# A change to a kernel

A Trainium2 kernel in raw Bass. Each change is traced through the code before it is run; then its result is given, and at the end why.

## The inputs

From the reference program:

~~~python
kernel_name = 'mk_gnn_resnorm_d2_gnn_r8_a1c2d4'
~~~

The reference program's inputs, by name, type and shape:

~~~text
x: float32 [6250, 128]
src: int32 [106250]
dst: int32 [106250]
edge_attr_128: float32 [106250, 128]
L0_gnn_W: float32 [256, 384]
L0_gnn_b: float32 [256]
L0_gnn_gamma: float32 [256]
L0_gnn_beta: float32 [256]
L1_gnn_W1: float32 [128, 64]
L1_gnn_b1: float32 [64]
L1_gnn_W2: float32 [64, 128]
L1_gnn_b2: float32 [128]
L1_gnn_gamma: float32 [128]
L1_gnn_beta: float32 [128]
~~~

## The kernel

This version passes the check below. Parts that the changes do not touch are left out, as marked.

~~~python
from contextlib import ExitStack
import concourse.bass as bass
from concourse import mybir
ALU = mybir.AluOpType
ACT = mybir.ActivationFunctionType
AX_X = mybir.AxisListType.X
F32 = mybir.dt.float32
BF16 = mybir.dt.bfloat16
I32 = mybir.dt.int32
I16 = mybir.dt.int16
F16 = mybir.dt.float16
PE_ENGINE = mybir.EngineType.PE
# ... lines 13 to 15 left out
P = 128
N_NODES, N_EDGES, H = 6250, 106250, 128
Z = 2 * H
BLOCKS = -(-N_NODES // P)
ROWS = BLOCKS * P
LAST = N_NODES - (BLOCKS - 1) * P
T_IN = N_EDGES // P
TAIL = N_EDGES - P * T_IN
T_ALL = T_IN + 1
G_IN = 10
N_GROUPS_IN = T_IN // G_IN
G = 8
SLOTS = -(-((N_EDGES + 2 * -(-BLOCKS // 2) * P) // P) // (2 * G)) * (2 * G)
N_GROUPS = SLOTS // G
HALF = SLOTS // 2
REC = H + 2
BN_EPS = 1e-5
LN_EPS = 1e-5
# ... lines 34 to 40 stand in the diff
    if not isinstance(value, int) or value > 0:
        eng.wait_ge(semaphore, value)
def settle(eng, turns):
    eng.sem_inc(turns, 1)
def groups(eng, front, back, n, slots, lag=1, head=None):
    def turn(g, s, use):
        if not isinstance(g, int) or g < n:
            front(g, s, use)
        if back is not None and not (isinstance(g, int) and g < lag):
            back(g - lag, (s - lag) % slots, use if s >= lag else use - 1)
    head = head or 2 * slots
# ... lines 52 to 56 left out
    if back is not None:
        for g in range(n, n + lag):
            turn(g, g % slots, g // slots + 1)
def build(nc, x, src, dst, edge, W, bias, gamma0, beta0, W1, b1, W2, b2, gamma1, beta1, out):
    ctx = ExitStack()
    with ctx:
        def sb(name, shape, dt):
            return ctx.enter_context(nc.sbuf_tensor(name, shape, dt))
        def sem(name):
            return ctx.enter_context(nc.semaphore(name))
        rec_rows = nc.dram_tensor("rec_d", ((SLOTS + BLOCKS) * P, REC), F32).ap()
# ... lines 68 to 74 stand in the diff
        ident = sb("ident", [P, P], F32)
        identb = sb("identb", [P, P], BF16)
        ones = sb("ones", [P, P], F32)
# ... lines 78 to 84 stand in the diff
        row0 = sb("row0", [P, P], F32)
        blk_row = sb("blk_row", [1, 3, P * 7], I32)
        srcloc = sb("srcloc", [P, SLOTS], F32)
        l1_loc = sb("l1_loc", [P, SLOTS], F32)
        l1_idx = sb("l1_idx", [P, SLOTS], I32)
        weT = sb("weT", [P, Z], F32)
        stat = sb("stat", [P, 16], F32)
        bn_s = stat[:, 0:2]
        bn_t = stat[:, 2:4]
        ARENA = 39560
        arena = sb("arena", [P, ARENA], F32)
# ... lines 96 to 98 left out
        def tmp(shape, dt):
            n = 1
            for s in shape:
                n *= s
            words = n if dt in (F32, I32) else -(-n // 2)
            v = arena[:, cursor[0]:cursor[0] + words]
            cursor[0] += words
            assert cursor[0] <= ARENA, cursor[0]
            if dt != F32:
                v = v.bitcast(dt)
                if dt in (BF16, I16, F16):
                    v = v[:, 0:n]
            if len(shape) == 2:
                v = v.rearrange("p (a b) -> p a b", a=shape[0])
            elif len(shape) == 3:
                v = v.rearrange("p (a b c) -> p a b c", a=shape[0], b=shape[1])
            return v
# ... lines 116 to 120 left out
        BIG = float(2 ** 17 + 1)
        FILLED = 7
        IN_SLOTS = 3
        src_i = tmp([T_PAD], I32)
        dst_i = tmp([T_PAD], I32)
        loc1 = tmp([T_PAD], F32)
        row_i = tmp([T_PAD], I32)
# ... lines 128 to 141 left out
        t_int = tile_f.bitcast(I32)
        PADS = SLOTS - T_ALL
        pad_rows = arena[:, ARENA - PADS * REC:ARENA]
        HB, HK = BLOCKS * G_IN, KEYS * G_IN
        hot_s = tmp([4, HB], BF16)
        hot_c = tmp([2, HK], BF16)
        hot_d = tmp([HK], BF16)
        upto_d = tmp([HK], BF16)
        not_first = tmp([HK], BF16)
        blkrep = tmp([HK], F16)
        tribig = tmp([P], BF16)
        onesb = tmp([P], BF16)
        minus = tmp([P], BF16)
        onesh = tmp([P], F16)
# ... lines 156 to 167 stand in the diff
        list_at = cursor[0]
        hot_tile = tmp([HOTS, SLOTS], F16)
        upto_s = tmp([3, HB], BF16)
        l_words = arena[:, list_at:list_at + 3 * SLOTS]
        assert list_at + 3 * SLOTS <= cursor[0]
        e_buf = tmp([IN_SLOTS, G_IN, REC], F32)
        e_idx = tmp([IN_SLOTS, G_IN], I32)
        t_buf = tmp([REC], F32)
        keep_at = cursor[0]
        PADS_FREE = BLOCKS - 2 - -(-PADS * REC * 2 // (3 * Z))
        fresh(early_at)
        off_lane = tmp([HOTS, P], F16)
        hot_lane = tmp([HOTS, 2, P], F16)
        fresh(keep_at)
        assert cursor[0] <= APARTS_AT, (cursor[0], APARTS_AT)
# ... lines 183 to 188 stand in the diff
        s_wt, s_we, s_xt, s_xe = sem("w_transposed"), sem("w_copied"), sem("x_transposed"), sem("x_copied")
        s_ab, s_bc = sem("ab_product"), sem("b_copied")
        s_p = [sem(f"a_part{i}") for i in range(3)]
        s_m = [sem(f"a_less_part{i}") for i in range(2)]
        s_bst = [sem(f"b_stored{i}") for i in range(2)]
        s_hs, s_cs = sem("src_hot_to_count"), sem("src_counted")
        s_hr, s_rg, s_rd, s_run = sem("src_hot"), sem("src_ranks"), sem("src_ranks_read"), sem("src_before")
        s_row = sem("rows_known")
        s_hc, s_cd = sem("dst_hot_to_count"), sem("dst_counted")
        s_hd, s_rgd, s_card = sem("dst_hot"), sem("dst_ranks"), sem("dst_places")
        s_blank = sem("table_blanked")
# ... lines 200 to 215 left out
        def zero_last_tiles(eng, kind, blocks, there):
            for b0 in range(blocks.start, blocks.stop, 13):
                n = min(13, blocks.stop - b0)
                _, last = nc.values_load_multi_w_load_instructions(
                    last_tile[0:1, b0:b0 + n], engines=[kind], min_val=0, max_val=SLOTS - 1,
                    skip_runtime_bounds_check_because="the tiles of a block end at or before the last slot")
                for k in range(n):
                    eng.dma_start(rec_d[:, bass.ds(last[k], 1), :], zeros.unsqueeze(1)).then_inc(there, 16)
# ... lines 224 to 228 left out
        with nc.Block() as block:
            @block.sync
            def _(sp):
# ... lines 232 to 236 left out
                sp.dma_start(bias_bc, bias.rearrange("(a n) -> a n", a=1).broadcast_to([P, Z])).then_inc(s_w, 16)
                sp.wait_ge(s_pz, 2)
                sp.dma_start(rec_d[:, T_ALL:SLOTS, :].rearrange("p t r -> p (t r)"), pad_rows).then_inc(s_tail0, 16)
                sp.dma_start(x_sb[:, 0:BLOCKS - 1, :], x[0:(BLOCKS - 1) * P, :].rearrange("(b p) f -> p b f", p=P)).then_inc(s_x, 16)
                sp.dma_start(x_sb[0:LAST, BLOCKS - 1, :], x[(BLOCKS - 1) * P:N_NODES, :]).then_inc(s_x, 16)
                def load(g, s):
                    sp.dma_start(e_buf[:, s, :, 0:H], edge_in[:, bass.ds(g * G_IN, G_IN), :]).then_inc(s_el[s], 16)
                for s in range(IN_SLOTS):
                    load(s, s)
                sp.dma_start(t_buf[0:TAIL, 0:H], edge[P * T_IN:N_EDGES, :]).then_inc(s_tl, 16)
                sp.wait_ge(s_tail0, 16)
                sp.wait_ge(s_last, 1)
# ... lines 249 to 254 stand in the diff
                        settle(sp, s_sp_turn)
                        load(IN_SLOTS * it + s, s)
# ... lines 257 to 263 stand in the diff
                sp.dma_start(blk_row[0:1, :, :], blk_d.rearrange("a p c -> a (p c)").unsqueeze(0)).then_inc(s_blkd, 16)
                sp.wait_ge(s_blkd, 32)
            @block.gpsimd
            def _(pool):
# ... lines 268 to 273 stand in the diff
                nc.gpsimd.memset(ident[:], 0.0).then_inc(s_const, 1)
                nc.gpsimd.memset(ones[:], 1.0).then_inc(s_const, 1)
                nc.gpsimd.memset(onesb, 1.0).then_inc(s_const, 1)
# ... lines 277 to 283 stand in the diff
                                        pattern=[[-1, P]], channel_multiplier=1).then_inc(s_const, 1)
                nc.gpsimd.affine_select(out=tri[:], in_=ones[:], compare_op=ALU.is_gt, fill=0.0, base=0,
                                        pattern=[[1, P]], channel_multiplier=-1).then_inc(s_const, 1)
                nc.gpsimd.affine_select(out=row0[:], in_=ones[:], compare_op=ALU.is_equal, fill=0.0, base=0,
                                        pattern=[[0, P]], channel_multiplier=1).then_inc(s_const, 1)
                for ramp, first in ((iota256[:], 1), (iota1b[:], 1), (iota1h[:], 1), (iota_t[:, :, 0:TILE_RUN], 0)):
                    nc.gpsimd.iota(ramp, [[1, ramp.shape[1]]] if len(ramp.shape) == 2 else [[ramp.shape[2], ramp.shape[1]], [1, ramp.shape[2]]],
                                   base=first, channel_multiplier=0, allow_small_or_imprecise_dtypes=True).then_inc(s_const, 1)
                nc.gpsimd.iota(tile_id, [[1, 7]], base=0, channel_multiplier=7, allow_small_or_imprecise_dtypes=True).then_inc(s_const, 1)
                pool.wait_ge(s_const, N_CONST + 1)
                nc.gpsimd.tensor_copy(identb[:], ident[:]).then_inc(s_const, 1)
                pool.wait_ge(s_const, N_CONST + 2)
                def scatter(it1, s):
                    pool.wait_ge(s_el[s], it1 * 16)
                    pool.wait_ge(s_er[s], it1 * 3)
                    settle(pool, s_turn)
                    for k in range(G_IN):
                        nc.gpsimd.indirect_dma_start(rec_rows, bass.IndirectOffsetOnAxis(e_idx[:, s, k:k + 1], 0),
# ... lines 302 to 313 left out
                nc.gpsimd.indirect_dma_start(rec_rows, bass.IndirectOffsetOnAxis(row_i[0:TAIL, T_IN:T_ALL], 0),
# ... lines 315 to 318 left out
            @block.scalar
            def _(act):
                act.wait_ge(s_wt, 1)
                nc.scalar.activation(wabT, bank(4), ACT.Copy).then_inc(s_we, 1)
                nc.scalar.activation(weT[:], bank(5)[:, 0:Z], ACT.Copy).then_inc(s_we, 1)
                def xt(b):
                    act.wait_ge(s_xt, b + 1)
                    if b >= 2:
                        act.wait_ge(s_ab, b - 1)
                    nc.scalar.activation(xT[:, b % 2, :], x_bank(b), ACT.Copy).then_inc(s_xe, 1)
# ... lines 329 to 335 stand in the diff
                    nc.scalar.activation(aparts[:, b, 0, :], bank(4 + b % 2)[:, 0:Z], ACT.Copy).then_inc(s_p[0], 1)
                    act.wait_ge(s_m[0], b + 1)
                    nc.scalar.activation(aparts[:, b, 1, :], bank(4 + b % 2)[:, 0:Z], ACT.Copy).then_inc(s_p[1], 1)
                    if b + 1 < BLOCKS:
                        xt(b + 1)
                    act.wait_ge(s_m[1], b + 1)
                    nc.scalar.activation(aparts[:, b, 2, :], bank(4 + b % 2)[:, 0:Z], ACT.Copy).then_inc(s_p[2], 1)
                    act.wait_ge(s_bc, b + 1)
                    act.dma_start(b_tab[b * P:(b + 1) * P, :], b_f[:, b % 2, :]).then_inc(s_bst[b % 2], 16)
                def fill(g, s, used):
# ... lines 346 to 349 left out
                    nc.scalar.activation(e_buf[:, s, :, H:H + 1].bitcast(I32).rearrange("p g a -> p (g a)"), dst_i[:, cols], ACT.Copy).then_inc(s_er[s], 1)
# ... lines 351 to 355 left out
                act.wait_ge(s_zero, 2)
# ... lines 357 to 368 left out
                nc.scalar.activation(t_buf[:, H:H + 1].bitcast(I32), dst_i[:, T_IN:T_ALL], ACT.Copy).then_inc(s_tr, 1)
# ... lines 370 to 410 left out
            def _(dve):
                n = [0]
                def after(ins):
                    n[0] += 1
                    ins.then_inc(s_kc, 1)
                    dve.wait_ge(s_kc, n[0])
                def hot(dest, hi, b):
                    n = dest.shape[1]
                    return nc.vector.tensor_tensor(by_col(dest), hi[:, bass.ds(b * G_IN, G_IN)].unsqueeze(1).broadcast_to([P, n // G_IN, G_IN]),
                                                   by_col(blkrep[:, 0:n]), ALU.is_equal)
                def sum_columns(dest, hots):
                    return nc.vector.tensor_tensor_scan(dest, not_first[:, 0:dest.shape[1]], hots, 0.0, ALU.mult, ALU.add)
                def block_tiles(counted, n):
# ... lines 424 to 426 left out
                    after(nc.vector.tensor_scalar(tiles[:, 0:n], tnum[:, 0:n], 1.0, None, ALU.max))
                    after(nc.vector.tensor_tensor_scan(tend[:, 0:n], tiles[:, 0:n], tiles[:, 0:n], 0.0, ALU.add, ALU.bypass))
                    after(nc.vector.tensor_tensor(tstart[:, 0:n], tend[:, 0:n], tiles[:, 0:n], ALU.subtract))
                def blocks_of(ids, found, n):
                    for c in range(7):
                        last = nc.vector.tensor_scalar(tcmp[:, c, 0:n], tend[:, 0:n], ids[:, c:c + 1], None, ALU.is_le)
                    after(last)
                    after(nc.vector.tensor_reduce(found, tcmp[:, :, 0:n], op=ALU.add, axis=AX_X))
                    after(nc.vector.tensor_scalar(found, found, float(n - 1), None, ALU.min))
                def tile_blocks():
# ... lines 437 to 450 stand in the diff
                    after(nc.vector.tensor_copy(tile_id4, tile_i))
                    blocks_of(tile_id4, blkf4, BLOCKS)
                    nc.vector.tensor_tensor(blki[:, 2, :], blkf, blkf4, ALU.subtract).then_inc(s_blk, 1)
                def key(hi, ids):
                    after(nc.vector.tensor_scalar(t_int, ids, 7, None, ALU.logical_shift_right))
# ... lines 456 to 462 stand in the diff
                for b in range(NB):
                    if b >= 4:
                        dve.wait_ge(s_cs, b - 3)
                    hot(hot_s[:, b % 4, :], hi_s, b).then_inc(s_hs, 1)
                    if b == 0:
                        after(nc.vector.scalar_tensor_tensor(tri[:], ident[:], BIG, tri[:], ALU.mult, ALU.add))
                        nc.vector.tensor_scalar(tribig, tri[:], -1.0, None, ALU.add).then_inc(s_tri, 1)
                        nc.vector.tensor_scalar(minus, ident[:], -1.0, None, ALU.mult).then_inc(s_tri, 1)
                after(nc.vector.tensor_scalar(t_int, src_i, P - 1, None, ALU.bitwise_and))
                after(nc.vector.tensor_scalar(loc1, t_int, 1.0, None, ALU.add))
                dve.wait_ge(s_cs, NB)
                block_tiles(COUNT_S, BLOCKS)
                after(nc.vector.tensor_scalar(total[:, 0:BLOCKS], tend[:, 0:BLOCKS], -1.0, 0.0, ALU.add, ALU.max))
# ... lines 476 to 488 left out
                after(nc.vector.tensor_scalar(v_a, src_i, float(EARLY_BLOCKS * P), float(PAIRS), ALU.is_ge, ALU.mult))
                after(nc.vector.tensor_tensor(hi_d, t_int, v_a, ALU.add))
                for b in range(NB):
# ... lines 492 to 504 left out
                    nc.vector.tensor_scalar(l_i, p_i, P - 1, None, ALU.bitwise_and)
                    after(nc.vector.tensor_scalar(k_i, p_i, 7, None, ALU.logical_shift_right))
                    nc.vector.scalar_tensor_tensor(row_i[:, b * G_IN:(b + 1) * G_IN], l_i, float(SLOTS), k_i, ALU.mult, ALU.add).then_inc(s_row, 1)
                tile_blocks()
                windows()
                after(nc.vector.tensor_scalar(early_src, tend[:, EARLY_BLOCKS - 1:EARLY_BLOCKS], float(EARLY_TILES), None, ALU.is_le))
                dve.wait_ge(s_cd, NB)
                block_tiles(COUNT_D, KEYS)
# ... lines 513 to 520 left out
                after(nc.vector.tensor_scalar(t_int, src_i, 3, None, ALU.bitwise_and))
                after(nc.vector.tensor_scalar(v_b, t_int, 512.0, 1.0, ALU.mult, ALU.add))
                after(nc.vector.tensor_scalar(t_int, dst_i, 2 * P - 1, None, ALU.bitwise_and))
                after(nc.vector.tensor_tensor(v_b, v_b, t_int, ALU.add))
                dve.sem_inc(s_val, 1)
                def hots(t, s, used):
                    if used is not None:
                        dve.wait_ge(s_list, used)
                    nc.vector.tensor_scalar(hot_tile[:, s, :].rearrange("p (a b) -> p a b", b=TILE_RUN), iota_t[:, :, 0:TILE_RUN],
                                            tile_f[:, bass.ds(t, 1)], None, ALU.is_equal).then_inc(s_hot, 1)
                def places(b):
# ... lines 532 to 537 left out
                    nc.vector.tensor_scalar(l_i, p_i, P - 1, None, ALU.bitwise_and)
# ... lines 539 to 554 left out
                    next_hot(it)
                    dve.wait_ge(s_card, 5 * it)
                    for k in range(G_IN):
                        hots((it - 1) * G_IN + k, k % HOTS, it * G_IN + (k + 1 - HOTS - G_IN))
                    places(it)
                dve.wait_ge(s_card, 5 * NB)
                for k in range(G_IN):
                    hots((NB - 1) * G_IN + k, k % HOTS, (NB - 1) * G_IN + k + 1 - HOTS)
                dve.wait_ge(s_list, T_PAD)
                both = psum[:, 4:8, 0:HALF]
                l_a, l_b, l_c = l_words[:, 0:SLOTS], l_words[:, SLOTS:2 * SLOTS].bitcast(I32), l_words[:, 2 * SLOTS:3 * SLOTS].bitcast(I32)
# ... lines 566 to 575 stand in the diff
                pe.wait_ge(s_const, 10)
                for h in range(2):
                    for part, dest in ((0, bank(4)[:, h * P:(h + 1) * P]), (1, bank(4)[:, Z + h * P:Z + (h + 1) * P]),
                                       (2, bank(5)[:, h * P:(h + 1) * P])):
                        last = nc.tensor.transpose(dest, w_sb[:, h, part * H:(part + 1) * H], ident[:])
                last.then_inc(s_wt, 1)
                def transpose(b):
                    if b >= 2:
                        pe.wait_ge(s_xe, b - 1)
                    nc.tensor.transpose(x_bank(b), x_sb[:, b, :], ident[:]).then_inc(s_xt, 1)
                def product(b):
# ... lines 587 to 621 left out
                def before(region, run):
                    return nc.tensor.matmul(region, onesh, run.unsqueeze(2).broadcast_to([P, run.shape[1], G_IN]),
# ... lines 624 to 669 left out
        Y_GROUPS = SLOTS // YG
        rec = tmp([YS, YG, REC], F32)
# ... lines 672 to 688 left out
        def piece(j):
            at = (j + 1) % CS * CG
            return slice(at, at + CG)
# ... lines 692 to 700 left out
        with nc.Block() as block:
            @block.sync
            def _(sp):
# ... lines 704 to 706 left out
                def load(g, s, use):
                    wait(sp, s_bg[s], (use - 1) * (16 * YG))
                    settle(sp, s_sp_turn)
                    for done in (s_sl, s_oh, s_et):
                        wait(sp, done, g - 3)
                        settle(sp, s_sp_turn)
# ... lines 713 to 720 left out
            def _(pool):
                def gather(g, s, use):
                    wait(pool, s_rl[s], use * 16)
                    wait(pool, s_za, 2 * g - 6)
                    settle(pool, s_turn)
                    for k in range(YG):
                        nc.gpsimd.indirect_dma_start(bg[:, s, k, :], None, b_tab,
                                                     bass.IndirectOffsetOnAxis(rec[:, s, k, H:H + 1].bitcast(I32), 0)).then_inc(s_bg[s], 16)
# ... lines 729 to 732 left out
            def _(dve):
                def hots(g, s, use):
                    wait(dve, s_rl[s], use * 16)
                    wait(dve, s_oht, g - 3)
                    for k in range(YG):
                        last = nc.vector.tensor_scalar(hot[:, s, k, :], iota1b[:], rec[:, s, k, H + 1:H + 2], None, ALU.is_equal)
# ... lines 739 to 755 left out
                def after(ins):
                    n[0] += 1
                    ins.then_inc(s_fc, 1)
                    dve.wait_ge(s_fc, n[0])
# ... lines 760 to 799 left out
            def _(pe):
# ... lines 801 to 811 left out
                def product(g, s, use):
                    _, blocks = nc.values_load_multi_w_load_instructions(
                        blk_row[0:1, 0, bass.ds(g * YG, YG)], engines=[PE_ENGINE], min_val=0, max_val=BLOCKS - 1,
# ... lines 815 to 843 left out
        x_ring = tmp([2, G, H + 1], F32)
# ... lines 845 to 853 left out
        PAUSE = EARLY_TILES // (CG * YG) // CS + 1
        assert EARLY_TILES == (PAUSE * CS - 1) * CG * YG
# ... lines 856 to 880 left out
        xb = tmp([2, G, H + 1], F32)
        gi = tmp([4, G], I32)
        agg1 = tmp([2 * PAIRS, H + 1], F32)
        enh = tmp([BLOCKS, H], F32)
        scr0 = enh
        x1b = tmp([BLOCKS, H], F32)
        hT = tmp([2, 512], F32)
        w1s = tmp([64], F32)
        b1s = tmp([1], F32)
        junk_a, junk_d = tmp([4, H], F32), tmp([4, H], F32)
        w2_mean = tmp([1], F32)
        fresh(BLOCKS * H)
# ... lines 893 to 899 stand in the diff
        BY_ACT = [range(16, 24), range(41, BLOCKS)]
        def span(blocks):
            return slice(blocks.start, blocks.stop)
        class Norm:
            def __init__(self, tag, parts):
                self.total, self.less_mean, self.squares, self.deviation, self.root, self.less_scaled, self.six, self.two = parts
                self.dve = sem(f"{tag}_dve_stats")
                self.act = sem(f"{tag}_act_deviation")
                self.inverted = sem(f"{tag}_inverse")
            def dve_stats(self, i, y):
# ... lines 910 to 955 left out
        x1e = flat[:, 0:EARLY_BLOCKS * (H + 1)].rearrange("p (b f) -> p b f", f=H + 1)
        x_ring2 = flat[:, 0:2 * G * (H + 1)].rearrange("p (s k f) -> p s k f", s=2, k=G)
        XS = 4
        def ring_slot(s):
            return x_ring[:, s, :, :] if s < 2 else x_ring2[:, s - 2, :, :]
        def ring_half(i):
            return x_ring if i == 0 else x_ring2
        rest = flat[:, EARLY_BLOCKS * (H + 1):]
        six = rest[:, 0:EARLY_BLOCKS * 6].rearrange("p (b f) -> p b f", f=6)
        two = rest[:, EARLY_BLOCKS * 6:EARLY_BLOCKS * 8].rearrange("p (b f) -> p b f", f=2)
        ve, re, te = (rest[:, EARLY_BLOCKS * i:EARLY_BLOCKS * (i + 1)] for i in (8, 9, 10))
        s_ek, s_x1e = sem("early_chain"), sem("early_x1")
        s_xe = [sem(f"x1_gathered{i}") for i in range(XS)]
        s_be = [sem(f"early_stored{i}") for i in range(2)]
        EARLY_IN = [len(range(i, EARLY, XS)) * (16 * G) for i in range(XS)]
        s_wl = sem("w12_loaded")
        hotg = flat[:, BLOCKS * H - 4 * G * P:].rearrange("p (s k n) -> p s k n", s=2, k=G)
# ... lines 973 to 980 left out
        DIRECT = N_GROUPS - EARLY
        ROUNDS = EARLY // 2
        RING = 6
        assert 4 * HEAD >= 2 * len(CH) + 1 and EARLY % 2 == 0 and DIRECT >= 4 * ROUNDS and 6 * G % RING == 0
        def first_tile(kind, n):
            return n * G if kind == "early" else n * G + EARLY * G
        def turns(eng, step):
# ... lines 988 to 999 left out
            for j, n in enumerate(range(4 * ROUNDS, DIRECT)):
                step(6 * ROUNDS + j, j, "direct", n, n % XS, n // XS + 1, before)
                before = (6 * ROUNDS + j, j, "direct", n)
        with nc.Block() as block:
            @block.sync
            def _(sp):
                def load(c, j, it):
                    if isinstance(c, int) and c < AHEAD:
                        return
                    if isinstance(c, int) and c == AHEAD:
                        for s in range(YS):
                            sp.wait_ge(s_zs[s], (Y_GROUPS // YS) * 16)
                    wait(sp, s_mt, CG * c - CG * (CS - 1))
                    settle(sp, s_sp_turn)
# ... lines 1014 to 1025 stand in the diff
                sp.dma_start(w2s[64:65, :], b2.rearrange("(a n) -> a n", a=1)).then_inc(s_wl, 16)
                with nc.allow_non_contiguous_dma(reason="a column, once"):
                    sp.dma_start(b1s[0:64, :], b1.rearrange("(p a) -> p a", a=1)).then_inc(s_wl, 16)
                for i, v in enumerate((gamma1, beta1)):
                    sp.dma_start(gb[:, i, :], v.rearrange("(a n) -> a n", a=1).broadcast_to([P, H])).then_inc(s_wl, 16)
                for n in range(EARLY):
                    sp.wait_ge(s_be[n // 2 % 2], (n // 4 + 1) * 16)
                    if n >= 2:
                        sp.wait_ge(s_sg, 24 * n - 40)
                    sp.dma_start(xb[:, n % 2, :, :].rearrange("p k f -> p (k f)"), early_d[:, n, :]).then_inc(s_xb2[n % 2], 16)
                sp.wait_ge(s_wl, 16 * 6)
            @block.gpsimd
# ... lines 1038 to 1044 stand in the diff
                        pool.wait_ge(s_xe[g % XS], (g // XS + 1) * (16 * G))
# ... lines 1046 to 1055 stand in the diff
                keep(EARLY // 2 - 1)
                for i in range(2):
                    pool.wait_ge(s_be[i], len(range(i, EARLY // 2, 2)) * 16)
                def rows(s):
                    for k in range(G):
                        nc.gpsimd.indirect_dma_start(ring_slot(s)[:, k, :], None, x1_tab, bass.IndirectOffsetOnAxis(gi[:, s, k:k + 1], 0)).then_inc(s_xe[s], 16)
                pool.wait_ge(s_xs, 48)
                settle(pool, s_turn)
                def gather(n, s, use):
                    wait(pool, s_gi, n + 1)
                    if s < 2:
# ... lines 1067 to 1069 left out
                    settle(pool, s_turn)
                    rows(s)
                groups(pool, gather, None, 4 * ROUNDS, XS, head=XS)
                for n in range(4 * ROUNDS, DIRECT):
                    pool.wait_ge(s_gi, n + 1)
                    before = n - XS
                    pool.wait_ge(s_sg, 8 * (3 * (before // 2) + 2 + before % 2 if before < 4 * ROUNDS else 2 * ROUNDS + before + 1))
                    rows(n % XS)
            @block.scalar
            def _(act):
# ... lines 1080 to 1121 left out
                act.wait_ge(s_xs, 16)
# ... lines 1123 to 1125 left out
                def columns(n, s, use):
                    if not (isinstance(n, int) and n < XS):
                        act.wait_ge(s_xe[s], (use - 1) * (16 * G) + EARLY_IN[s])
                    nc.scalar.activation(gi[:, s, :], l1_idx[:, bass.ds(n * G + EARLY * G, G)], ACT.Copy).then_inc(s_gi, 1)
                    if not isinstance(n, int):
                        return
                    if n % 2 == 1 and n // 2 < len(CH):
                        relu(n // 2)
                    if n % 2 == 0 and 1 <= n // 2 <= len(CH):
                        enhanced(n // 2 - 1)
                def relu(c):
                    nb = CH[c][1]
                    act.wait_ge(s_m1, c + 1)
                    if c >= 2:
                        act.wait_ge(s_m2, c - 1)
                    nc.scalar.activation(hT[0:64, c % 2, 0:nb * P], bank(6)[0:64, 0:nb * P], ACT.Relu, bias=b1s[0:64, :]).then_inc(s_m1c, 1)
                def enhanced(c):
                    b0, nb = CH[c]
                    act.wait_ge(s_m2, c + 1)
                    for k in range(nb):
# ... lines 1146 to 1151 stand in the diff
                    _, firsts = nc.values_load_multi_w_load_instructions(
                        blk_row[0:1, 0, :].rearrange("a (g k) -> a g k", k=YG)[:, bass.ds(c * CG, CG), 0], engines=[DVE_ENGINE], min_val=0, max_val=BLOCKS - 1,
                        skip_runtime_bounds_check_because="the ids are clamped when made")
                    return firsts
                def add(c, j, g, first):
                    n, r = c * CG + g, ring(j, g)
                    wait(dve, s_sc, n + 1)
                    wait(dve, s_fl, n + 2)
                    dest = agg[:, bass.ds(first, YG), :].rearrange("p a f -> p (a f)")
                    nc.vector.tensor_tensor(dest, bank(4 + r), dest, ALU.add).then_inc(s_fl, 1)
                def hots(c, g):
                    wait(dve, s_sc, c * CG + (g - CG + 1))
                    for k in range(YG):
                        t = (c * CG + g) * YG + k
                        last = nc.vector.tensor_scalar(hotf[:, g, k, :], iota1, srcloc[:, bass.ds(t, 1)], None, ALU.is_equal)
                    last.then_inc(s_hf, 1)
                def step(c, j, it):
                    u, v = chunk_half(j, 0), chunk_half(j, 1)
                    dve.wait_ge(s_lg, c + 1)
                    dve.wait_ge(s_v, c + 1)
                    nc.vector.scalar_tensor_tensor(v, ex[:, j % 2, :, :], -1.0, v, ALU.mult, ALU.max).then_inc(s_spl, 1)
                    dve.wait_ge(s_sig, c + 1)
                    before = not (isinstance(c, int) and c == 0)
                    if before:
                        firsts = adds(c - 1)
                    dve.wait_ge(s_spl, c + 1)
                    for g in range(CG):
                        nc.vector.tensor_tensor(u[:, g, :], u[:, g, :], v[:, g, :], ALU.mult).then_inc(s_msgT, 1)
# ... lines 1180 to 1185 stand in the diff
                                        2.0, None, ALU.mult).then_inc(s_fl, 1)
                n_early = [0]
                def early(ins):
                    n_early[0] += 1
                    ins.then_inc(s_ek, 1)
                    dve.wait_ge(s_ek, n_early[0])
                def normalise_early():
                    dve.wait_ge(s_fl, EARLY_TILES // YG + 2)
                    for b in range(EARLY_BLOCKS):
                        last = nc.vector.bn_stats(six[:, b, :], agg[:, b, :])
                    early(last)
                    for b in range(EARLY_BLOCKS):
# ... lines 1198 to 1200 left out
                    early(nc.vector.tensor_scalar(re.bitcast(I32), ve.bitcast(I32), 1, None, ALU.logical_shift_right))
                    early(nc.vector.tensor_scalar(re.bitcast(I32), re.bitcast(I32), -1.0, float(0x5f3759df), ALU.mult, ALU.add))
# ... lines 1203 to 1207 left out
                    nc.vector.memset(x1e[:, :, H:H + 1], 1.0)
                    for b in range(EARLY_BLOCKS):
                        last = nc.vector.tensor_scalar(x1e[:, b, 0:H], agg[:, b, :], two[:, b, 0:1], re[:, b:b + 1], ALU.subtract, ALU.mult)
# ... lines 1211 to 1223 left out
                def pairs_of(kind, n):
                    _, pairs = nc.values_load_multi_w_load_instructions(
                        blk_row[0:1, 1, bass.ds(first_tile(kind, n), G)], engines=[DVE_ENGINE], min_val=0, max_val=PAIRS - 1,
# ... lines 1227 to 1233 left out
                def hots_and_adds(u, place, kind, n, s, use, before):
# ... lines 1235 to 1237 left out
                    for k in range(G):
                        t = first_tile(kind, n) + k
                        last = nc.vector.tensor_scalar(hotg[:, place % 2, k, :], iota256[:], l1_loc[:, bass.ds(t, 1)], None, ALU.is_equal)
                        if before is not None:
                            if k == G - 1:
# ... lines 1243 to 1248 left out
                def enhanced(c):
# ... lines 1250 to 1254 left out
                    rows_of_gamma = gb[:, 0, :].unsqueeze(1).broadcast_to([P, nb, H])
                    nc.vector.tensor_tensor(enh[:, b0:b0 + nb, :], bank(7)[:, 0:nb * P].rearrange("p (b n) -> p b n", n=P), rows_of_gamma, ALU.mult).then_inc(s_m2d, 1)
                    nc.vector.tensor_tensor(xg[:, b0:b0 + nb, :], x1[:, b0:b0 + nb, 0:H], rows_of_gamma, ALU.mult)
                dve.sem_inc(s_fg, 1)
# ... lines 1259 to 1265 left out
                nc.vector.tensor_tensor(x1b, x1[:, :, 0:H], gb[:, 1, :].unsqueeze(1).broadcast_to([P, BLOCKS, H]), ALU.add).then_inc(s_xb, 1)
                turns(dve, hots_and_adds)
                pairs = pairs_of("direct", DIRECT - 1)
                for k in range(G):
                    pair_add(2 * ROUNDS + DIRECT - 1, DIRECT - 1 - 4 * ROUNDS, k, pairs[k])
            @block.tensor
            def _(pe):
# ... lines 1273 to 1279 left out
                def segment(c, j, g):
                    n, r = c * CG + g, ring(j, g)
                    _, window = nc.values_load_multi_w_load_instructions(
                        blk_row[0:1, 2, bass.ds(n * YG, YG)], engines=[PE_ENGINE], min_val=0, max_val=YG - 1,
                        skip_runtime_bounds_check_because="every block has a tile, so four tiles in a row lie in four blocks in a row")
                    wait(pe, s_fl, n - 1)
                    nc.tensor.matmul(bank(4 + r), zerob, identb[:].unsqueeze(1).broadcast_to([P, YG, P]), start=True, stop=False, skip_group_check=True)
# ... lines 1287 to 1330 left out
                def product(u, place, kind, n, s, use, before):
# ... lines 1332 to 1336 left out
                    else:
                        wait(pe, s_xe[s], use * (16 * G) + EARLY_IN[s])
                    rows = xb[:, s, :, :] if kind == "early" else ring_slot(s)
                    for k in range(G):
# ... lines 1341 to 1359 left out
        with nc.Block() as block:
            @block.sync
            def _(sp):
# ... lines 1363 to 1368 left out
                sp.dma_start(out[(BLOCKS - 1) * P:N_NODES, :], enh[0:LAST, BLOCKS - 1, :]).then_inc(s_out, 16)
# ... lines 1370 to 1435 left out
def kernel(**inputs):
# ... lines 1437 to 1442 left out
    for name in _INS:
        a = _np.ascontiguousarray(inputs[name])
        arrays[f"in_{name}"] = a
        args.append(nc.dram_tensor(f"in_{name}", a.shape, _mybir.dt.from_np(a.dtype), kind="ExternalInput").ap())
    args.append(nc.dram_tensor("out_0", (N_NODES, H), _mybir.dt.float32, kind="ExternalOutput").ap())
# ... lines 1448 to 1450 left out
~~~

## The check

Each version is built for the chip and then run in the instruction-level simulator with its race detector on. The run must end, and the outputs must be finite and agree with the reference within bounds. A version can fail by a data race, a semaphore race, a deadlock, NaN or inf, wrong values, a read of memory that it has not written, or a refusal by the build. The simulator fills memory that was never written with NaN and refuses most reads of bytes that still belong to an earlier tile. The race detector takes semaphore waits and drains, with what follows from them, as order. Queue order serves between TensorE's matmuls and transposes, except in the row-tile case below; on another engine it does not order a compute instruction's write after an earlier compute instruction's read, whatever the distance. It also counts as data races, when nothing orders them, two engines on one PSUM bank and 32-partition quadrant, reads included; two matmuls from different row tiles of one tiling mode into one bank and quadrant; and two Pool instructions in which different Q7 cores both read or both write the same 16 partitions, the cores being counted from each operand's start partition. A wait on an engine's compute instruction covers its earlier compute instructions. Most reads of SBUF or PSUM bytes last written under another tensor's name are refused, padding included.

## Change 1, to the kernel above

~~~diff
--- before.py
+++ after.py
@@ -34,7 +34,9 @@
 ALPHA = 0.2
 INVALID = 127 * P
 TILE_RUN = 80
-EARLY, EARLY_BLOCKS, EARLY_TILES = 34, 16, 300
+EARLY, EARLY_BLOCKS, EARLY_TILES = 36, 16, 300
+LAST_FIRST = 2
+END_TILES = LAST_FIRST * G
 PAIRS = -(-BLOCKS // 2)
 KEYS = 2 * PAIRS
 def wait(eng, semaphore, value):
@@ -68,7 +70,8 @@
         rec_d = rec_rows[0:SLOTS * P].rearrange("(p t) r -> p t r", p=P)
         b_tab = nc.dram_tensor("b_tab", (ROWS, Z), F32).ap()
         z_d = nc.dram_tensor("z_d", (P, SLOTS // 4, 4 * Z), F32).ap()
-        x1_tab = nc.dram_tensor("x1_tab", (ROWS + EARLY_BLOCKS * P, H + 1), F32).ap()
+        PAD_ROW, EARLY_ROW = ROWS, ROWS + P
+        x1_tab = nc.dram_tensor("x1_tab", (EARLY_ROW + EARLY_BLOCKS * P, H + 1), F32).ap()
         early_d = nc.dram_tensor("early_d", (P, EARLY, G * (H + 1)), F32).ap()
         blk_d = nc.dram_tensor("blk_d", (3, P, 7), I32).ap()
         x_sb = sb("x_sb", [P, BLOCKS, H], F32)
@@ -78,7 +81,7 @@
         tri = sb("tri", [P, P], F32)
         iota256 = sb("iota256", [P, 2 * P], F32)
         iota1 = iota256[:, 0:P]
-        need = sb("need", [P, 1], I32)
+        need = sb("need", [P, 2], I32)
         iota1b = sb("iota1b", [P, P], BF16)
         iota1h = sb("iota1h", [P, P], F16)
         iota_t = sb("iota_t", [P, SLOTS // TILE_RUN, TILE_RUN + 2], F16)
@@ -156,12 +159,14 @@
         run_s, run_d = tmp([4, BLOCKS], F16), tmp([KEYS], F16)
         total = tmp([KEYS], F32)
         tiles, tend, tstart = tmp([KEYS], F32), tmp([KEYS], F32), tmp([KEYS], F32)
-        early_src, early_key = tmp([1], F32), tmp([1], F32)
+        early_src, early_key, end_empty = tmp([1], F32), tmp([1], F32), tmp([1], F32)
+        tile_in_list = tmp([7], F32)
         tnum, last_tile = tmp([KEYS], I32), tmp([BLOCKS], I32)
         tcmp, blkf, tile_id = tmp([7, KEYS], F32), tmp([7], F32), tmp([7], F32)
         blki = tmp([3, 7], I32)
         blkf4, tile_id4, tile_i = tmp([7], F32), tmp([7], F32), tmp([7], I32)
         zeros = tmp([REC], F32)
+        lane, lane_row, pad_dst, pad_row = tmp([1], I32), tmp([1], I32), tmp([1], I32), tmp([1], F32)
         pos10, pos_d = tmp([G_IN], F32), tmp([G_IN], F32)
         p_i, l_i, k_i = tmp([G_IN], I32), tmp([G_IN], I32), tmp([G_IN], I32)
         HOTS = 5
@@ -183,6 +188,7 @@
         s_const, s_ci, s_x, s_w = sem("const"), sem("const_int"), sem("x_loaded"), sem("w_loaded")
         s_sl0, s_dl0 = sem("src_loaded"), sem("dst_loaded")
         s_turn, s_sp_turn = sem("pool_turns"), sem("sync_turns")
+        s_lane0 = sem("lane_numbers")
         s_tail0, s_zero, s_last = sem("last_tiles_zeroed"), sem("zeros_ready"), sem("last_tiles_known")
         s_pz, s_lz, s_lza = sem("pad_rows_made"), sem("pads_zeroed_by_sync"), sem("pads_zeroed_by_act")
         s_kc, s_tri = sem("key_chain"), sem("stationaries_made")
@@ -249,6 +255,7 @@
                 sp.wait_ge(s_zero, 2)
                 zero_last_tiles(sp, SP_ENGINE, LAST_BY_SP, s_lz)
                 sp.dma_start(x1_tab[0:ROWS, :].rearrange("(p b) f -> p (b f)", p=P), pad_rows[:, 0:BLOCKS * (H + 1)]).then_inc(s_blank, 16)
+                sp.dma_start(x1_tab[PAD_ROW:PAD_ROW + P, :], pad_rows[:, 0:H + 1]).then_inc(s_blank, 16)
                 with sp.Fori(1, N_GROUPS_IN // IN_SLOTS) as it:
                     for s in range(IN_SLOTS):
                         sp.wait_ge(s_es[s], it * (16 * G_IN))
@@ -257,7 +264,7 @@
                 for g in range(N_GROUPS_IN // IN_SLOTS * IN_SLOTS, N_GROUPS_IN):
                     sp.wait_ge(s_es[g % IN_SLOTS], g // IN_SLOTS * (16 * G_IN))
                     load(g, g % IN_SLOTS)
-                sp.wait_ge(s_blank, 16)
+                sp.wait_ge(s_blank, 32)
                 sp.wait_ge(s_blk, 3)
                 sp.dma_start(blk_d.rearrange("a p c -> p a c"), blki).then_inc(s_blkd, 16)
                 sp.wait_ge(s_blkd, 16)
@@ -268,6 +275,7 @@
                 nc.gpsimd.memset(src_i[:, T_IN:T_PAD], INVALID).then_inc(s_ci, 1)
                 nc.gpsimd.memset(dst_i[:, T_IN:T_PAD], INVALID).then_inc(s_ci, 1)
                 nc.gpsimd.memset(x_sb[:, BLOCKS - 1, :], 0.0).then_inc(s_ci, 1)
+                nc.gpsimd.iota(lane, [[1, 1]], base=0, channel_multiplier=1).then_inc(s_lane0, 1)
                 nc.gpsimd.memset(zeros, 0.0).then_inc(s_zero, 1)
                 nc.gpsimd.iota(blkrep, [[1, KEYS], [0, G_IN]], base=0, channel_multiplier=0,
                                allow_small_or_imprecise_dtypes=True).then_inc(s_const, 1)
@@ -277,7 +285,6 @@
                 nc.gpsimd.memset(onesh, 1.0).then_inc(s_const, 1)
                 nc.gpsimd.memset(not_first, 1.0).then_inc(s_const, 1)
                 pool.wait_ge(s_zero, 1)
-                nc.gpsimd.memset(zeros.bitcast(I32)[:, H:H + 1], N_NODES).then_inc(s_zero, 1)
                 pool.wait_ge(s_const, 6)
                 nc.gpsimd.memset(by_col(not_first)[:, :, 0], 0.0).then_inc(s_const, 1)
                 nc.gpsimd.affine_select(out=ident[:], in_=ident[:], compare_op=ALU.not_equal, fill=1.0, base=0,
@@ -329,7 +336,7 @@
                 def tables(b):
                     act.wait_ge(s_ab, b + 1)
                     if b == PADS_FREE:
-                        act.wait_ge(s_blank, 16)
+                        act.wait_ge(s_blank, 32)
                     if b >= 2:
                         act.wait_ge(s_bst[b % 2], 16 * (b // 2))
                     nc.scalar.activation(b_f[:, b % 2, :], bank(4 + b % 2)[:, Z:2 * Z], ACT.Copy).then_inc(s_bc, 1)
@@ -437,14 +444,19 @@
                     blocks_of(tile_id, blkf, BLOCKS)
                     nc.vector.tensor_copy(blki[:, 0, :], blkf).then_inc(s_blk, 1)
                 def tile_pairs():
-                    blocks_of(tile_id, blkf, KEYS)
+                    after(nc.vector.tensor_scalar(tile_in_list, tile_id, float(END_TILES), float(SLOTS), ALU.is_lt, ALU.mult))
+                    after(nc.vector.scalar_tensor_tensor(tile_in_list, tile_id, -float(END_TILES), tile_in_list, ALU.add, ALU.add))
+                    blocks_of(tile_in_list, blkf, KEYS)
                     after(nc.vector.tensor_scalar(blkf4, blkf, float(PAIRS), -float(PAIRS), ALU.is_ge, ALU.mult))
                     nc.vector.tensor_tensor(blki[:, 1, :], blkf, blkf4, ALU.add).then_inc(s_blk, 1)
                 def early_enough():
-                    after(nc.vector.tensor_scalar(early_key, tend[:, PAIRS - 1:PAIRS], float(G * EARLY), None, ALU.is_ge))
+                    after(nc.vector.tensor_scalar(end_empty, tend[:, KEYS - 1:KEYS], float(SLOTS - END_TILES), None, ALU.is_le))
+                    after(nc.vector.tensor_scalar(early_key, tend[:, PAIRS - 1:PAIRS], float(G * EARLY - END_TILES), None, ALU.is_ge))
                     after(nc.vector.tensor_tensor(early_src, early_src, early_key, ALU.mult))
-                    after(nc.vector.tensor_scalar(early_key, early_src, float(ROWS), None, ALU.mult))
-                    nc.vector.tensor_scalar(need[:], early_src, -32.0, 48.0, ALU.mult, ALU.add)
+                    after(nc.vector.tensor_tensor(early_src, early_src, end_empty, ALU.mult))
+                    after(nc.vector.tensor_scalar(early_key, early_src, float(EARLY_ROW), None, ALU.mult))
+                    nc.vector.tensor_scalar(need[:, 0:1], early_src, -32.0, 48.0, ALU.mult, ALU.add)
+                    nc.vector.tensor_scalar(need[:, 1:2], end_empty, -1.0, 2.0, ALU.mult, ALU.add)
                 def windows():
                     after(nc.vector.tensor_copy(tile_i, tile_id))
                     after(nc.vector.tensor_scalar(tile_i, tile_i, 2, 2, ALU.logical_shift_right, ALU.logical_shift_left))
@@ -456,7 +468,13 @@
                     after(nc.vector.tensor_copy(hi, t_int))
                 nc.vector.memset(pad_rows, 0.0).then_inc(s_pz, 1)
                 dve.wait_ge(s_pz, 1)
-                nc.vector.memset(pad_rows.bitcast(I32).rearrange("p (t r) -> p t r", r=REC)[:, :, H], N_NODES).then_inc(s_pz, 1)
+                dve.wait_ge(s_lane0, 1)
+                after(nc.vector.tensor_scalar(lane_row, lane, 15, None, ALU.bitwise_and))
+                after(nc.vector.tensor_scalar(pad_dst, lane_row, float(N_NODES), None, ALU.add))
+                nc.vector.tensor_copy(pad_rows.bitcast(I32).rearrange("p (t r) -> p t r", r=REC)[:, :, H], pad_dst.broadcast_to([P, PADS])).then_inc(s_pz, 1)
+                dve.wait_ge(s_zero, 1)
+                nc.vector.tensor_copy(zeros.bitcast(I32)[:, H:H + 1], pad_dst).then_inc(s_zero, 1)
+                nc.vector.tensor_scalar(pad_row, lane, float(PAD_ROW), None, ALU.add)
                 dve.wait_ge(s_sl0, 32)
                 key(hi_s, src_i)
                 dve.wait_ge(s_const, 10)
@@ -566,10 +584,17 @@
                 after(nc.vector.tensor_copy(l_a.rearrange("p (a n) -> p a n", a=2), both[:, 0:2, :]))
                 after(nc.vector.tensor_copy(l_b.rearrange("p (a n) -> p a n", a=2), both[:, 2:4, :]))
                 after(nc.vector.tensor_scalar(l_c, l_b, 511, None, ALU.bitwise_and))
-                after(nc.vector.tensor_copy(l1_loc[:], l_c))
+                turned = ((slice(END_TILES, SLOTS), slice(0, SLOTS - END_TILES)), (slice(0, END_TILES), slice(SLOTS - END_TILES, SLOTS)))
+                for to, frm in turned:
+                    after(nc.vector.tensor_copy(l1_loc[:, to], l_c[:, frm]))
                 after(nc.vector.tensor_scalar(l_c, l_b, 9, None, ALU.logical_shift_right))
-                after(nc.vector.scalar_tensor_tensor(l1_idx[:], l_a, 4.0, l_c, ALU.mult, ALU.add))
-                after(nc.vector.tensor_scalar(l1_idx[:, 0:G * EARLY], l1_idx[:, 0:G * EARLY], early_key, None, ALU.add))
+                for to, frm in turned:
+                    after(nc.vector.scalar_tensor_tensor(l1_idx[:, to], l_a[:, frm], 4.0, l_c[:, frm], ALU.mult, ALU.add))
+                padded = l_words[:, 0:SLOTS]
+                after(nc.vector.tensor_scalar(padded[:, END_TILES:G * EARLY], l1_loc[:, END_TILES:G * EARLY], 0.0, early_key, ALU.is_gt, ALU.mult))
+                after(nc.vector.tensor_tensor(l1_idx[:, END_TILES:G * EARLY], l1_idx[:, END_TILES:G * EARLY], padded[:, END_TILES:G * EARLY], ALU.add))
+                after(nc.vector.tensor_scalar(padded, l1_loc[:], 0.0, pad_row, ALU.is_equal, ALU.mult))
+                after(nc.vector.tensor_tensor(l1_idx[:], l1_idx[:], padded, ALU.max))
             @block.tensor
             def _(pe):
                 pe.wait_ge(s_w, 32)
@@ -893,7 +918,7 @@
         gb = tmp([2, H], F32)
         w2s = tmp([H], F32)
         assert cursor[0] <= (BLOCKS + 3) * H
-        s_xs = sem("x1_stored")
+        s_xs, s_end = sem("x1_stored"), sem("rows_of_end_final")
         eps = stat[:, 14:15]
         PARTS = [slice(0, 24), slice(24, BLOCKS)]
         BY_DVE = [range(0, 16), range(24, 41)]
@@ -1014,12 +1039,14 @@
                     sp.dma_start(zl[:, piece(j), :, :].rearrange("p g h n -> p g (h n)"), z_d[:, bass.ds(c * CG, CG), :]).then_inc(s_zl[j], 16)
                 def store_early():
                     sp.wait_ge(s_x1e, 1)
-                    sp.dma_start(x1_tab[ROWS:ROWS + EARLY_BLOCKS * P, :].rearrange("(b p) f -> p b f", p=P), x1e).then_inc(s_xs, 16)
+                    sp.dma_start(x1_tab[EARLY_ROW:EARLY_ROW + EARLY_BLOCKS * P, :].rearrange("(b p) f -> p b f", p=P), x1e).then_inc(s_xs, 16)
                 chunks(sp, load, store_early, CS - 1)
                 for i, part in enumerate(PARTS):
                     sp.wait_ge(s_x1w, i + 1)
                     sp.wait_ge(s_x1a, i + 1)
                     sp.dma_start(x1_tab[0:ROWS, :].rearrange("(b p) f -> p b f", p=P)[:, part, :], x1[:, part, :]).then_inc(s_xs, 16)
+                sp.wait_ge(s_xs, 48)
+                sp.sem_inc(s_end, 1)
                 sp.wait_ge(s_fl, CHUNKS * CG + 2)
                 sp.dma_start(w1s, W1).then_inc(s_wl, 16)
                 sp.dma_start(w2s[0:64, :], W2).then_inc(s_wl, 16)
@@ -1038,7 +1065,8 @@
             def _(pool):
                 nc.gpsimd.memset(eps, LN_EPS).then_inc(s_eps, 1)
                 ready = nc.gpsimd.value_load(need[0:1, 0:1], min_val=16, max_val=48)
-                pool.wait_ge(s_xs, ready)
+                end_ready = nc.gpsimd.value_load(need[0:1, 1:2], min_val=1, max_val=2)
+                pool.wait_ge(s_end, end_ready)
                 settle(pool, s_turn)
                 def keep(q):
                     for g in (2 * q, 2 * q + 1):
@@ -1046,10 +1074,13 @@
                     pool.dma_start(early_d[:, 2 * q:2 * q + 2, :].rearrange("p g c -> p (g c)"),
                                    ring_half(q % 2).rearrange("p s k f -> p (s k f)")).then_inc(s_be[q % 2], 16)
                 for g in range(EARLY):
+                    if g == LAST_FIRST:
+                        pool.wait_ge(s_xs, ready)
+                        settle(pool, s_turn)
                     if g >= XS and g % 2 == 0:
                         pool.wait_ge(s_be[g // 2 % 2], g // XS * 16)
                     for k in range(G):
-                        nc.gpsimd.indirect_dma_start(ring_slot(g % XS)[:, k, :], None, x1_tab,
+                        nc.gpsimd.indirect_dma_start(ring_slot(g % XS)[:, k, :], None, x1_tab[0:EARLY_ROW, :] if g < LAST_FIRST else x1_tab,
                                                      bass.IndirectOffsetOnAxis(l1_idx[:, g * G + k:g * G + k + 1], 0)).then_inc(s_xe[g % XS], 16)
                     if g >= 2 and g % 2 == 0:
                         keep(g // 2 - 1)
@@ -1146,6 +1177,8 @@
                         last = nc.scalar.activation(junk_a[:, k, :], bank(7)[:, k * P:(k + 1) * P], ACT.Square, accum_out=enh_squares[:, b0 + k:b0 + k + 1])
                     last.then_inc(s_m2c, 1)
                 groups(act, columns, None, DIRECT, XS, head=4 * HEAD)
+                for n in range(DIRECT // XS * XS, DIRECT):
+                    columns(n, n % XS, n // XS + 1)
             @block.vector
             def _(dve):
                 def adds(c):
@@ -1180,6 +1213,7 @@
                         if before:
                             add(c - 1, (j - 1) % CS, g, firsts[g])
                         hots(c, g)
+                dve.sem_inc(s_end, 1)
                 nc.vector.memset(zerob, 0.0).then_inc(s_zw, 1)
                 nc.vector.memset(agg[:, BLOCKS:BLOCKS + 3, :].rearrange("p b f -> p (b f)"), 0.0).then_inc(s_fl, 1)
                 nc.vector.tensor_scalar(agg[:, 0:BLOCKS, :].rearrange("p b f -> p (b f)"), x_sb[:].rearrange("p b f -> p (b f)"),
~~~

### Trace

**Step 1. Hunks in order.**
- Constants: EARLY 34→36, new LAST_FIRST=2, END_TILES=16.
- `x1_tab` gains P rows at PAD_ROW=ROWS; early rows move to EARLY_ROW=ROWS+P.
- `need` becomes [P,2].
- Arena: 12 new words (`end_empty`, `tile_in_list`, `lane`, `lane_row`, `pad_dst`, `pad_row`).
- New `s_lane0`. SP: second blank DMA; two waits on `s_blank` 16→32, one SP's and one ACT's.
- Pool: `lane` iota added, memset of `zeros` column H removed.
- DVE: pad destinations, `zeros` column, `pad_row`, rotated pair ids, `end_empty`, rotated `l1_loc`/`l1_idx`.
- Third block: `s_end`, incremented by SP and DVE; Pool waits on it, and on `s_xs` for `ready` at g=2; ACT gets a tail of `columns`.

**Step 2. Numbers.** BLOCKS=49, ROWS=6272, PAIRS=25, KEYS=50. (106250+6400)//128=880, so SLOTS=880 and N_GROUPS=110. DIRECT=74, ROUNDS=18, 4·18=72≤74, EARLY is even and 6·8 % 6=0. The printed terms of the assert hold. EARLY_IN is 9·128=1152 for all four slots.

**Step 3. Pad values and `zeros`.** Does anyone lose the removed memset? `s_zero` got two Pool increments; now Pool gives one, and DVE gives the second after `dve.wait_ge(s_zero, 1)`, so the write after write is ordered. SP and ACT still wait for 2. Pool's `wait_ge(s_zero, 1)` can only be met first by its own memset, since the DVE increment follows it. `lane` is written by Pool ahead of its printed waits and DVE waits `s_lane0`, so no cycle. `lane_row` and `pad_dst` are each closed by `after`. The values are 6250..6265, below 6272, so they are valid `b_tab` rows. `pad_row` has no wait of its own, but dozens of later `after` waits on DVE cover it before it is read.

**Step 4. The pad rows.** SP writes `pad_rows[:, 0:H + 1]` into 128 rows after `s_pz` reached 2. Columns 0..127 are zero and column 128 carries an integer near 6250, a finite tiny float. Both `s_blank` DMAs are awaited at 32, by SP and by ACT ahead of overwriting the `pad_rows` area with `aparts`. That closes the reuse.

**Step 5. Rotation.** `turned` sends list tiles 0..863 to slots 16..879 and 864..879 to slots 0..15. For tile ids, id 0 gives 0−16+880=864 and id 16 gives 0, which agrees. Id 864 may exceed every `tend`; the count 50 is clamped to 49, giving pair 24, a legal index. Its `l1_loc` is 0, and `iota256` starts at 1, so the hots are all zero and nothing is added.

Indices: real entries have loc>0, and slots 16..287 get EARLY_ROW added only there. Empty entries get max(0, PAD_ROW+lane). `padded` reuses `l_a`, whose last read is closed by `after`. Values stay below 2^24, so fp32 is exact. Immediate and [P,1] fp32 scalars are legal on VectorE.

**Step 6. Conditions.** `early_key` asks `tend[24] ≥ 288−16=272`, the same 272 as before (34·8), and slots 16..287 hold list tiles 0..271: consistent. `end_empty` asks total tiles ≤864; about 830 plus half a tile per key is about 855. If false, `need` falls back to 48 and 2, still correct.

**Step 7. `s_end`.** Can different increments meet the wait for 1? The DVE `sem_inc` stands at body level, before the `zerob` memset, so it fires at the start of the block. SP's increment follows `wait_ge(s_xs, 48)`, which follows its waits on `s_x1w`, raised by normalisation work far later on DVE than that `sem_inc`, judging by its name and by BY_DVE; the raising lines themselves are left out. With that, DVE's is always first, and 2 requires SP's. SP's wait for 48 depends only on its own three stores, not on Pool's gathers, so the fallback does not hang.

**Step 8. Early gathers, DRAM side.** Groups 0 and 1 start with no store done. Their view is `x1_tab[0:EARLY_ROW, :]`, 6400 rows, all blanked in the first block, so the never-written early rows are outside it. The largest index is 6272+127=6399. Do these gathers race with SP's stores to rows 0..6271? With `end_empty` they touch only rows 6272..6399, which nobody writes again. Groups 2 and on wait for `s_xs`, as before; real rows are early ones and pads go to the pad rows.

**Step 9. Early gathers, SBUF side.** `x1e` and `x_ring2` are the same words, `flat[:, 0:2064]` (16·129 = 2·8·129). Would a gather overwrite `x1e` while SP stores it? Slots 0 and 1 are `x_ring`; slot 2 is first written at g=2, behind `pool.wait_ge(s_xs, ready)`. That closes it, and it explains LAST_FIRST=2. `x_ring` itself is now written from the block's start. It comes from `tmp`, but the cursor before it is left out, and z stores of the preceding block are still awaited in this one (`s_zs` at c == AHEAD). Whether `x_ring` shares words with their source cannot be seen in the printed lines.

**Step 10. Counts after EARLY=36.** `keep` runs for q=0..17, nine per parity; SP's n=35 asks `s_be[1]` for 9·16, and Pool's final waits are 144 each. `s_xe` after the early phase is 1152 per slot.

Direct tail: n=72, 73. Pool has before=68, 69: 8·(3·34+2)=832 and 840. Direct 68 is step 6·17+1=103, so 104 steps ·8=832: exact. SP's `s_sg` wait for n=35 is 800, within reach.

74 is not a multiple of 4. ACT's `groups` loop body is partly left out; the added `columns(72)` and `columns(73)` suit a loop of whole fours ending at 71. They wait `s_xe` for 18·128+1152, the 18 gathers n=0..68 of slot 0 and n=1..69 of slot 1. Neither calls `relu` or `enhanced` unless `CH` has 36 entries, and 13 chunks of four blocks suffice. The final `pair_add` is 2·18+73=109 at place 1, equal to 6·18+1.

**Step 11. Space.** Twelve arena words, one `need` word and a few semaphores; the cursor total against APARTS_AT cannot be formed.

**Step 12. Weighing.** No printed line breaks. The remaining risk is the unseen placement of `x_ring`, a possible data race, then the arena assert. The riskiest visible access is the unordered gather of groups 0 and 1, closed by the never-rewritten pad rows and by the `s_xs` wait at g=2. The forecast is that the version will pass.

Verdict before the run: it passes the check (chance of passing: 73 in 100).

### Result

The version passed the check. It also gave the right result on a Trainium2 chip.

## Why change 1 passed

A near version deadlocked:

~~~text
DeadlockException: Deadlock detected!
simulate(): machine quiescent with 5 timeline(s) still parked — deadlock:
  The program has branches, so an instruction said to be still to come may never run.
  Core 0: PL is stuck at I-11146 (EventSemaphore, just before kernel.py:1091): list_columns (Sem227) is 72 and must be >= 73. Everything found on this core that adds to it has run; ACT I-11777 (Activation, kernel.py:1159) is the last in program order.
[cut]
~~~

From that version to this one (the hunks that bear on the fault; 5 others are left out):

~~~diff
--- before.py
+++ after.py
@@ -1177,4 +1178,6 @@
                     last.then_inc(s_m2c, 1)
                 groups(act, columns, None, DIRECT, XS, head=4 * HEAD)
+                for n in range(DIRECT // XS * XS, DIRECT):
+                    columns(n, n % XS, n // XS + 1)
             @block.vector
             def _(dve):
~~~

The weakest place is the change of EARLY from 34 to 36. DIRECT = N_GROUPS − EARLY falls from 76, which XS = 4 divides, to 74, which it does not. `groups(act, columns, None, DIRECT, XS, head=4 * HEAD)` has no `back`, so the printed drain loop under `if back is not None` adds nothing. Its main loop is left out, but the near version's run shows where it stops.

There `list_columns` stood at 72 "and must be >= 73", and everything found that adds to it had run. 72 is 74 // 4 · 4. The wait is likely Pool's `pool.wait_ge(s_gi, n + 1)` at n = 72, from its hand-written tail `for n in range(4 * ROUNDS, DIRECT)`; Pool's own `groups` call covers exactly 4 · 18 = 72.

The two lines `for n in range(DIRECT // XS * XS, DIRECT):` and `columns(n, n % XS, n // XS + 1)` issue turns 72 and 73 on ScalarE, so `s_gi` reaches 74. Before the change 76 was a whole number of fours, and that alone protected the same call.

The deciding rule comes from the code and the message: every turn that a consumer counts must be issued by its producer. The near version, which lacks the two lines, stopped at such a wait in the simulator; nothing printed tells of a run of it on a chip.

The trace in hindsight. The forecast was right. Step 10 decided it: "74 is not a multiple of 4", with `columns(72)` and `columns(73)` given as the missing turns, and their wait of 18 · 128 + 1152 recounts to 3456. Step 12 ranked another access as the riskiest, although this one is where the near version stopped. Step 7 rested on the left-out lines that raise `s_x1w`, step 9 on the left-out cursor before `x_ring`, step 10 on the left-out loop of `groups`, and step 11 on a sum that cannot be formed. The pass settles those doubts for the simulator and the build: no race was reported on `x_ring`, `s_end` was accepted and the arena fitted. The right result on the chip is reported as well.

To carry over. When a change alters a trip count fed to an unrolled loop helper, divide the new count by the unroll on every engine. Check that each producer issues the remainder its consumers wait for.
